# A change to a kernel

A Trainium2 kernel in raw Bass. Each change is traced through the code before it is run; then its result is given, and at the end why.

## The inputs

The reference program's inputs, by name, type and shape:

~~~text
x: float32 [6250, 256]
src: int32 [106250]
dst: int32 [106250]
edge_weight: float32 [106250]
L0_gnn_weight: float32 [256, 256]
L0_gnn_bias: float32 [256]
L1_gnn_W: float32 [256, 256]
L1_gnn_b: float32 [256]
L1_gnn_mag_w: float32 [1, 256]
L1_gnn_mag_b: float32 [1]
L1_gnn_attn_w: float32 [1, 512]
L2_gnn_W: float32 [256, 256]
L2_gnn_a: float32 [1, 512]
L3_gnn_w_neigh: float32 [256, 256]
L3_gnn_w_self: float32 [256, 256]
L3_gnn_b_self: float32 [256]
~~~

## The kernel

This version passes the check below. Parts that the changes do not touch are left out, as marked.

~~~python
from contextlib import ExitStack
import concourse.bass as bass
from concourse import mybir
P = 128
F32 = mybir.dt.float32
BF16 = mybir.dt.bfloat16
I32 = mybir.dt.int32
ALU = mybir.AluOpType
ACT = mybir.ActivationFunctionType
AX = mybir.AxisListType
N, D, E = 6250, 256, 106250
NB = -(-N // P)
TAIL = N - (NB - 1) * P
ET = -(-E // P)
EC = -(-ET // P)
W = D + 3
# ... lines 17 to 19 left out
S_REAL = ET + NB - 1
ITERS = -(-S_REAL // RING)
S = ITERS * RING
# ... lines 23 to 29 left out
ACC_BANKS = 4
SLOTS = 40
GR = 20
NG = S // GR
TURNS = S // SLOTS
BATCH = 5
HOTS = 10
CMP = 10
SUBS = GR // BATCH
OWN = 4
# ... lines 40 to 42 left out
KEEP = 8
LAST = 64
# ... lines 45 to 50 left out
def gnn_program(nc, x, src, dst, edge_weight, w0, bias0, w1, b1, mag_w, mag_b, attn_w, w2, a2,
                w_neigh, w_self, b_self, out):
    with ExitStack() as ctx:
# ... lines 54 to 56 left out
        def sem(name):
            if name not in sems:
                sems[name] = ctx.enter_context(nc.semaphore(name))
            return sems[name]
        X = sb("X", [P, NB, D])
        H = sb("H", [P, NB, W])
        A = sb("A", [P, NB, W])
        G = sb("G", [P, RING, W])
        onehot = sb("onehot", [P, RING, P])
        plain = sb("plain", [P, RING, P], BF16)
        src_tab = sb("src_tab", [P, S + RING], I32)
        dst_tab = sb("dst_tab", [P, S])
# ... lines 69 to 74 stand in the diff
        ix = sb("ix", [P, 2 * RING], I32)
        iota_node = sb("iota_node", [P, P])
        iota_part = sb("iota_part", [P, 1])
        ident = sb("ident", [P, P])
        wT = {n: sb(n, [P, 2, D]) for n in ("w0T", "w1T", "w2T", "wnT", "wsT")}
        zero_col = sb("zero_col", [P, 1])
        wide_rows = sb("wide_rows", [P, 4, D])
# ... lines 82 to 84 left out
        u_parts = wide["bb"].bitcast(BF16)
        vT = onehot[:, :, :].rearrange("p k e -> p (k e)")[:, 0:UN * D].rearrange("p (k d) -> p k d", k=UN)
        junk = G[:, 0:UN, 0:D]
# ... lines 88 to 95 left out
        x_flat = X[:, :, :].rearrange("p b d -> p (b d)")
        g2 = x_flat[:, 0:RING * W].rearrange("p (k w) -> p k w", k=RING)
        o = RING * W
        oht = x_flat[:, o:o + RING * P].rearrange("p (k e) -> p k e", k=RING)
        o += RING * P
        plain2 = x_flat[:, o:o + RING * P // 2].bitcast(BF16).rearrange("p (k e) -> p k e", k=RING)
        o += RING * P // 2
        junk0 = x_flat[:, o:o + 2 * D].rearrange("p (k d) -> p k d", k=2)
        o += 2 * D
        assert o <= NB * D
# ... lines 106 to 108 left out
        table = nc.dram_tensor("table", [NB * P, W], F32, kind="Internal").ap()
        rows_dram = nc.dram_tensor("rows_dram", [S, P], BF16, kind="Internal").ap()
# ... lines 111 to 116 stand in the diff
        turned = [psum[:, k % 4, 0:D] for k in range(UN)]
        product = [psum[:, 4 + k % 4, 0:D] for k in range(UN)]
        ncol = {}
        def col(name):
            if name not in ncol:
                ncol[name] = len(ncol)
                assert len(ncol) <= 36
            return cols[:, ncol[name], :]
        def colb(name, b):
            c = col(name)
            return c[:, bass.ds(b, 1)]
# ... lines 128 to 137 stand in the diff
        equal = g_flat[:, RSW // 2:RSW // 2 + GR * P // 2].bitcast(BF16).rearrange("p (k e) -> p k e", k=GR)
        assert RSW % 2 == 0 and RSW // 2 + GR * P // 2 <= RING * W
# ... lines 140 to 142 left out
        dst_rows = plain_flat[:, 0:2 * BATCH * P].rearrange("p (m k e) -> p m k e", m=2, k=BATCH)
        hot_t = spare[:, 0:BATCH * P].bitcast(BF16).rearrange("p (m k e) -> p m k e", m=2, k=BATCH)
# ... lines 145 to 148 left out
        assert 2 * CW <= RING * P and CW // 2 <= 5 * P
# ... lines 150 to 162 left out
        same_g = e_flat[:, 10 * GR + 6:10 * GR + 8]
# ... lines 164 to 168 left out
        iota_s = a_flat[:, EC * S:EC * S + S]
# ... lines 170 to 191 left out
        tno_i = h_flat[:, o:o + EC].bitcast(I32)
        tno = h_flat[:, o + 8:o + 8 + EC]
        prev_i = h_flat[:, o + 16:o + 16 + EC].bitcast(I32)
        prev_b = h_flat[:, o + 24:o + 24 + EC].bitcast(I32)
        last_b = h_flat[:, o + 32:o + 32 + EC].bitcast(I32)
        t_start = h_flat[:, o + 40:o + 40 + EC]
        t_end = h_flat[:, o + 48:o + 48 + EC]
        iota_i = h_flat[:, o + 64:o + 64 + S].bitcast(I32)
        o += 64 + S
        wraw = h_flat[:, o:o + 4 * 2 * D].rearrange("p (n c d) -> p n c d", n=4, c=2)
        o += 8 * D
        row_a, row_b = h_flat[0:1, o:o + S + 1], h_flat[0:1, o + S + 1:o + 2 * S + 2]
        assert o + 2 * S + 2 <= NB * W and EC * S + S <= NB * W
        FULL = (ET - 1) // P
        WHOLE = ET - 1 - FULL * P
        REST = E - (ET - 1) * P
# ... lines 208 to 213 stand in the diff
                for k in range(UN):
# ... lines 215 to 218 left out
        class Chain:
            def __init__(self, eng, name):
                self.eng, self.sem, self.n, self.turn, self.each = eng, sem(name), 0, None, 0
            def __call__(self, ins):
                ins.then_inc(self.sem, 1)
                self.n += 1
                self.eng.wait_ge(self.sem, self.n if self.turn is None else self.turn * self.each + self.n)
            def loop_begin(self, i, each):
                self.turn, self.each, self.first = i, each, self.n
# ... lines 228 to 239 stand in the diff
        def batch_in(eng, q, i, j, ahead=0):
            eng.wait_ge(sem(f"batch_in{j}"), i * (16 * BATCH) + 16 * BATCH * (q * TURNS + 1 + ahead))
        def blk(t, b, lo=0, hi=D):
            return t[:, bass.ds(b, 1), lo:hi].rearrange("p b d -> p (b d)")
        @block.sync
        def _(sp):
# ... lines 246 to 254 left out
            with nc.allow_non_contiguous_dma(reason="one number of each tile"):
# ... lines 256 to 264 left out
            sp.dma_start(wide["bb"], bias0.rearrange("(p d) -> p d", p=1).to_broadcast([P, D])).then_inc(sem("weights_in"), 16)
            for name, row in (("mag", mag_w), ("at_s", attn_w[:, 0:D]), ("at_t", attn_w[:, D:2 * D])):
                sp.dma_start(wide[name], row.to_broadcast([P, D])).then_inc(sem("vectors_in"), 16)
            sp.dma_start(mag_b_col[:, :], mag_b.rearrange("(p d) -> p d", p=1).to_broadcast([P, 1])).then_inc(sem("weights_in"), 16)
            sp.wait_ge(sem("x_padded"), 1)
            sp.dma_start(X[:, 0:NB - 1, :], x[0:(NB - 1) * P, :].rearrange("(b p) d -> p b d", p=P)).then_inc(sem("x_in"), 16)
            sp.dma_start(X[0:TAIL, NB - 1, :], x[(NB - 1) * P:N, :]).then_inc(sem("x_in"), 16)
# ... lines 272 to 274 left out
            def steps_of(first):
                return nc.values_load_multi_w_load_instructions(
                    b_tab[0:1, bass.ds(first, RING)], engines=(mybir.EngineType.SP,), min_val=0, max_val=LAST + NB - 1)[1]
            def store_sum0(i, v, k):
                out_ = sums_dram[bass.ds(block_of(sp, v), 1)]
                sp.wait_ge(sem("added"), i * RING + (ACC_BANKS + k + 1))
                sp.sem_inc(sem("sp_go"), 1)
                sp.dma_start(out_.rearrange("o p w -> (o p) w"), running[:, k % KEEP, :],
                             cond=v >> 6).then_inc(sem(f"stored{k % KEEP}"), 16)
            def store_sums0():
                with sp.Fori(0, ITERS) as i:
                    vs = steps_of(i * RING)
                    for k in range(RING):
# ... lines 288 to 315 stand in the diff
                sp.dma_start(rows_dram[c * P:c * P + n, :], rows_out[0:n, c, :]).then_inc(sem("steps_out"), 16)
                sp.dma_start(cuts_dram[c * P:c * P + n, :], cuts_out[0:n, c, 0:P + 1]).then_inc(sem("steps_out"), 16)
# ... lines 318 to 323 stand in the diff
                sp.dma_start(running[:, KEEP - 1, D:W], x[0:P, 0:W - D]).then_inc(sem("running_full"), 16)
            store_sums0()
            sp.wait_ge(sem("steps_out"), 16 * (2 * EC + 2))
            sums_back(0)
            sp.wait_ge(sem("x_padded"), 2)
# ... lines 329 to 334 stand in the diff
                    sp.dma_start(row, links_dram[n:n + 1, :]).then_inc(sem("links_in"), 16)
# ... lines 336 to 351 stand in the diff
            sp.wait_ge(sem("out_stored"), 32)
        @block.gpsimd
        def _(pool):
# ... lines 355 to 360 left out
            def gather_group(i, each, shift, slots, ix0):
                for k in range(RING):
                    if k % HALF == 0:
                        pool.wait_ge(sem("ix_ready"), i * (each // HALF) + ((shift + k) // HALF + 1))
                    pool.wait_ge(sem("slot_used"), i * each + (shift + k + 1))
                    pool.sem_inc(sem("pool_go"), 1)
                    pool.indirect_dma_start(slots[:, k, :], None, table,
# ... lines 368 to 373 stand in the diff
                    pool.indirect_dma_start(ring[:, s % SLOTS, :], None, table,
                                            bass.IndirectOffsetOnAxis(src_tab[:, s:s + 1], 0)
                                            ).then_inc(sem(f"batch_in{s // BATCH % (SLOTS // BATCH)}"), 16)
            def gathers_layer0():
                with pool.Fori(0, ITERS // 2) as i:
# ... lines 379 to 381 left out
            def stage(n, source):
                pool.wait_ge(sem("v_ready"), n + 1)
                with pool.Fori(0, OUTER) as i:
                    for k in range(UN):
                        pool.wait_ge(sem("turned_kept"), i * UN + (n * NB + k + 1))
                        pool.sem_inc(sem("pool_go"), 1)
                        pool.tensor_copy(staged[:, k, :], blk(source, i * UN + k)).then_inc(sem("staged"), 1)
            pool.wait_ge(sem("table_stored"), 16)
            gathers_layer0()
            stage(0, A)
# ... lines 392 to 405 left out
        def _(pe):
            pe.sem_inc(sem("slot_used"), 2 * RING)
            pe.sem_inc(sem("used"), SLOTS)
# ... lines 409 to 434 left out
            def transform(n, weight, bias=None):
                def turn(b, k, j):
                    pe.wait_ge(sem("staged"), j + 1)
                    pe.wait_ge(sem("turned_kept"), j + (UN - 2))
                    for c in range(2):
                        ins = pe.transpose(turned[k][:, c * P:c * P + P], staged[:, k, c * P:c * P + P], ident[:, :])
                    ins.then_inc(sem("turned"), 1)
# ... lines 442 to 456 left out
            def sum_step0(i, each, shift, slots, k):
                pe.wait_ge(sem("hot"), i * each + (shift + k + 1 + 2 * RING))
                pe.wait_ge(sem("added"), i * each + (shift + k + 1))
# ... lines 460 to 462 left out
            def sum_step(q, i, k):
                if q < 2:
                    pe.wait_ge(sem("hot_w"), i * SLOTS + (q * S + GR + k + 1))
                elif k % BATCH == 0:
                    pe.wait_ge(sem("hot_1"), i * (SLOTS // BATCH) + (k // BATCH + 1))
                    batch_in(pe, q, i, k // BATCH)
                pe.wait_ge(sem("sum_added"), i * SLOTS + (q * S + k + 1))
                pe.matmul(psum[:, k % ACC_BANKS, 0:W], hots[:, k % HOTS, :], ring[:, k, :],
                          start=True, stop=True).then_inc(sem("used"), 1)
# ... lines 472 to 478 left out
            def own_blocks(first):
                vs = nc.values_load_multi_w_load_instructions(
                    b_tab[0:1, bass.ds(first, RING)], engines=(mybir.EngineType.PE,), min_val=0, max_val=LAST + NB - 1)[1]
                return [block_of(pe, v) for v in vs]
            def own_row(i, shift, bs, k):
# ... lines 484 to 486 left out
                pe.matmul(psum[:, 4 + k % 2, 0:D + 1], oht[:, k, :], blk(H, bs[k], 0, D + 1),
                          start=True, stop=True).then_inc(sem("own_row"), 1)
            def sums_layer0():
# ... lines 490 to 493 left out
                with pe.Fori(0, ITERS // 2) as i:
# ... lines 495 to 499 left out
                            sum_step0(i, 2 * RING, g * RING, g_of[g], k)
# ... lines 501 to 516 stand in the diff
                pe.transpose(psum[0:GR, 4, 0:P], cand, ident[:, :]).then_inc(sem("scores_t"), 1)
            def turn_ends(n):
                pe.wait_ge(sem("ends"), n)
                pe.sem_inc(sem("pe_go"), 1)
                pe.transpose(psum[0:1, 5, 0:GR], run_max[:, P - 1:P], ident[0:GR, 0:GR])
                pe.transpose(psum[0:1, 5, GR:2 * GR], back_max[:, 0:1], ident[0:GR, 0:GR]).then_inc(sem("ends_t"), 1)
# ... lines 523 to 527 left out
            def turn_maxima(n):
                pe.wait_ge(sem("maxima"), n)
                pe.sem_inc(sem("pe_go"), 1)
                pe.transpose(psum[:, 7, 0:GR], run_max, ident[0:GR, 0:GR]).then_inc(sem("maxima_t"), 1)
# ... lines 532 to 535 left out
            def softmax_sums():
# ... lines 537 to 545 left out
                def turn(i, last):
                    for h in range(2):
                        on = not (last and h)
                        n = i * 2 + (h + 2)
                        for k in range(GR):
                            sum_step(0, i, h * GR + k)
                            if on and k == 8:
                                turn_scores(n)
                            if on and k == 10:
                                turn_ends(n)
                            if on and k == 12:
                                turn_links(n)
                            if on and k == 14:
# ... lines 559 to 568 stand in the diff
                    own_batch(1, 0, 0, m, m)
                def turn(i, last):
                    for h in range(2):
                        for k in range(GR):
                            sum_step(1, i, h * GR + k)
# ... lines 574 to 585 stand in the diff
            transform(0, wT["w0T"])
            if LAYERS > 1:
# ... lines 588 to 597 left out
        def _(act):
            chain = Chain(act, "act_step")
            def func(out_, in_, f, **kw):
                kw.setdefault("bias", zero_col[:, 0:1])
                return act.activation(out_, in_, f, **kw)
# ... lines 603 to 612 left out
            def indices(i, each, shift, half, ix0=0):
                act.wait_ge(sem("slot_used"), i * each + (shift + half * HALF + HALF))
                act.copy(ix[:, ix0 + half * HALF:ix0 + half * HALF + HALF],
                         src_tab[:, bass.ds(i * each + (shift + half * HALF), HALF)]).then_inc(sem("ix_ready"), 1)
            def weigh0(i, each, shift, k, par=0):
                act.wait_ge(sem("slot_used"), i * each + (shift + k + 1 + RING))
# ... lines 619 to 626 left out
            def weigh(q, i, t):
                if t % CMP == 0:
                    act.wait_ge(sem("equal_in"), i * (SLOTS // CMP) + (q * (S // CMP) + t // CMP + 1))
                act.wait_ge(sem("used"), i * SLOTS + (SLOTS + q * S + t + 1 - HOTS))
                func(hots[:, t % HOTS, :], equal[:, t % GR, :], ACT.Identity,
                     scale=cg[t // GR][:, t % GR:t % GR + 1]).then_inc(sem("hot_w"), 1)
            def dst_rows_in(i, first):
                act.wait_ge(sem("hot_t"), i * (2 * SUBS) + (first + 1))
                act.sem_inc(sem("act_go"), 1)
                m = first % 2
                act.dma_start(dst_rows[:, m, :, :],
                              rows_dram[bass.ds(i * SLOTS + first * BATCH, BATCH), :].rearrange("(o k) e -> o k e", o=1)
                              .to_broadcast([P, BATCH, P])).then_inc(sem(f"dst_rows{m}"), 16)
            def weighted(q):
                if q == 1:
                    act.wait_ge(sem("table_stored"), 48)
                    for first in range(SUBS):
                        dst_rows_in(0, first)
                group_coefs(q, 0, 0)
                def turn(i, last):
                    for h in range(2):
                        for k in range(GR):
                            if q == 1 and k in (0, 3, 7, 11) and not (last and h):
                                dst_rows_in(i, SUBS + h * SUBS + (0, 3, 7, 11).index(k))
# ... lines 651 to 660 stand in the diff
            def relu_norm(n):
                act.wait_ge(sem("rstd_ready"), n + 1)
                with act.Fori(0, OUTER) as i:
                    for k in range(UN):
                        b = i * UN + k
                        ins = func(blk(H, b), blk(X, b), ACT.Relu, bias=colb("nmr", b), scale=colb("rstd", b))
                    ins.then_inc(sem("h_ready"), 1)
                chain.eng.wait_ge(sem("h_ready"), OUTER * (n + 1))
            def square_sums(source, name, go, n, done):
                act.wait_ge(sem(go), n)
                with act.Fori(0, OUTER) as i:
                    for k in range(UN):
# ... lines 673 to 675 left out
                        ins = func(vT[:, k, :], blk(source, b), ACT.Square, accum_out=colb(name, b))
# ... lines 677 to 719 left out
            def node_func(n, out_, in_, f, **kw):
                act.wait_ge(sem("arg_ready"), n)
                func(out_, in_, f, **kw).then_inc(sem("value_ready"), 1)
# ... lines 723 to 778 left out
        def _(dve):
            chain = Chain(dve, "vec_step")
            ts, tt, stt = dve.tensor_scalar, dve.tensor_tensor, dve.scalar_tensor_tensor
# ... lines 782 to 794 left out
            dve.sem_inc(sem("added"), ACC_BANKS)
            dve.sem_inc(sem("hot"), 2 * RING)
            dve.sem_inc(sem("own_used"), 2)
            dve.sem_inc(sem("sum_added"), ACC_BANKS)
# ... lines 799 to 818 left out
            for c in range(EC):
                ins = ts(pick[:, c, :], iota_s, t_start[:, c:c + 1], None, ALU.is_ge)
            chain(ins)
            for c in range(EC):
                ins = stt(pick[:, c, :], iota_s, t_end[:, c:c + 1], pick[:, c, :], ALU.is_le, ALU.mult)
# ... lines 824 to 829 left out
            for h in range(2):
# ... lines 831 to 835 left out
                chain(tt(iota_s[:, a:z], iota_s[:, a:z], psum[:, 6 + h, 0:SH], ALU.subtract))
                chain(stt(dst_tab[:, a:z], iota_s[:, a:z], -float(P), psum[:, h, 0:SH], ALU.mult, ALU.add))
                chain(tt(own_out[:, a:z], own_out[:, a:z], psum[:, h, 0:SH], ALU.is_equal))
# ... lines 839 to 844 stand in the diff
            dve.sem_inc(sem("tables_kept"), 1)
            chain(ts(own_out, own_out, -1.0, BIG, ALU.add, ALU.mult))
            dve.wait_ge(sem("dst_turned"), 1)
            for c in range(EC):
# ... lines 849 to 874 left out
            def layernorm(n):
                sweep(dve, chain, lambda b, k: dve.bn_stats(out=blk(stats, b, 0, 6), in_=blk(X, b)))
# ... lines 877 to 881 left out
                chain(stt(col("t2"), col("t2"), 0.25, col("t2"), ALU.mult, ALU.mult))
                chain(stt(mv[:, :, 1], col("t1"), 1.0 / D, col("t2"), ALU.mult, ALU.add))
# ... lines 884 to 886 left out
                stt(col("nmr"), mv[:, :, 0], -1.0, col("rstd"), ALU.mult, ALU.mult).then_inc(sem("rstd_ready"), 1)
                dve.wait_ge(sem("h_ready"), OUTER * (n + 1))
            def compare(out_, first, n):
                return tt(out_, iota_node[:, :].rearrange("p (o n) -> p o n", o=1).to_broadcast([P, n, P]),
                          dst_tab[:, bass.ds(first, n)].rearrange("p (s o) -> p s o", o=1).to_broadcast([P, n, P]),
                          ALU.is_equal)
            def add_sum0(i, each, shift, k):
                dve.wait_ge(sem("slot_used"), i * each + (2 * RING + shift + k + 1))
                dve.wait_ge(sem(f"stored{k % KEEP}"), i * (each // KEEP * 16) + ((shift + k) // KEEP * 16 + 16))
# ... lines 896 to 909 stand in the diff
            def ring_in(q, i, h):
                for j in range(SUBS):
                    batch_in(dve, q, i, h % 2 * SUBS + j, h // 2)
            def guard(out_, in_, least=MIN_NORM ** 2):
                chain(ts(out_, in_, least, None, ALU.max))
# ... lines 915 to 925 left out
            def rows(source, k_scale, b):
                return ts(blk(source, b), blk(source, b), colb(k_scale, b), None, ALU.mult)
            dve.wait_ge(sem("x_in"), 32)
# ... lines 929 to 973 left out
            dve.wait_ge(sem(f"stored{KEEP - 1}"), 16)
# ... lines 975 to 989 left out
            dve.wait_ge(sem("sums_back"), 16)
# ... lines 991 to 1100 left out
            dve.wait_ge(sem("x_in"), 64)
            sweep(dve, chain, lambda b, k: stt(blk(X, b), blk(A, b), colb("t1", b), blk(X, b), ALU.mult, ALU.add))
            def best_scores(i, h):
                ring_in(0, i, h)
                at = ring[:, h % 2 * GR:h % 2 * GR + GR, :]
                chain(tt(tg, at[:, :, AUX3], not_own[:, bass.ds(i * SLOTS + h * GR, GR)], ALU.add))
                tt(cand, tg, at[:, :, AUX2], ALU.max).then_inc(sem("scores"), 1)
# ... lines 1108 to 1113 left out
            def row_links(i, h):
# ... lines 1115 to 1122 left out
                tt(link_out, back_row[:, 1:GR + 1], no_link[:, bass.ds(s0 + 1, GR)], ALU.add).then_inc(sem("links"), 1)
# ... lines 1124 to 1126 left out
            def group_maxima(i, h):
# ... lines 1128 to 1130 left out
                dve.tensor_tensor_scan(run_max[:, ::-1], cut[:, 1:P + 1][:, ::-1], back_max[:, ::-1], links[:, 1:2],
                                       ALU.add, ALU.max).then_inc(sem("maxima"), 1)
            def softmax_exponents(i, h):
                dve.wait_ge(sem("maxima_t"), i * 2 + (h + 1))
                dve.wait_ge(sem("coef_ready"), i * 2 + (h + 1))
                tt(zg[h % 2], ring[:, h % 2 * GR:h % 2 * GR + GR, AUX2], psum[:, 7, 0:GR],
                   ALU.subtract).then_inc(sem("z_ready"), 1)
            def fade_first(i, h):
                dve.wait_ge(sem("fade_t"), i * 2 + (h + 1))
                chain(stt(fade_1, psum[:, 7, P:P + 1], -1.0, is_first[:, bass.ds(i * 2 + h, 1)], ALU.add, ALU.mult))
                chain(ts(same_g[:, h:h + 1], fade_1, 1.0, same_tab[:, bass.ds(i * SLOTS + h * GR, 1)], ALU.add, ALU.mult))
            def softmax_sums():
                dve.wait_ge(sem("links_in"), 16 * 5)
                equals(0, 0, 0)
                equals(0, 0, CMP)
# ... lines 1146 to 1148 left out
                group_maxima(0, 0)
# ... lines 1150 to 1158 stand in the diff
                                equals(0, i, (h + 1) * GR)
                            if k == 6:
                                best_scores(i, h + 1)
                            if k == 8:
                                row_maxima(i, h + 1)
                            if k == 10:
                                row_links(i, h + 1)
                            if k == 12:
                                group_maxima(i, h + 1)
                            if k == 14:
# ... lines 1169 to 1184 stand in the diff
                chain(dve.tensor_copy(col("t0"), col("u")))
# ... lines 1186 to 1189 left out
                dve.sem_inc(sem("u_parts"), 1)
            def turned_hots(i, first):
                dve.wait_ge(sem(f"dst_rows{first % 2}"), i * (16 * SUBS) + 16 * (first // 2 + 1))
                dve.wait_ge(sem("own_done"), i * (2 * SUBS) + (first + 1))
                ts(hot_t[:, first % 2, :, :].rearrange("p k e -> p (k e)"),
                   dst_rows[:, first % 2, :, :].rearrange("p k e -> p (k e)"), iota_part[:, 0:1], None,
                   ALU.is_equal).then_inc(sem("hot_t"), 1)
            def leaky_exponents(i, h):
                ring_in(1, i, h)
                dve.wait_ge(sem("own_done"), i * (2 * SUBS) + (2 + SUBS * (h + 1)))
                dve.tensor_reduce(tg, psum[:, 4 + h % 2, 0:GR * OWN].rearrange("p (k c) -> p k c", c=OWN)[:, :, 0:3], AX.X,
                                  ALU.add).then_inc(sem("own_taken"), 1)
                dve.wait_ge(sem("own_taken"), i * 2 + (h + 3))
                chain(tt(tg, tg, ring[:, h % 2 * GR:h % 2 * GR + GR, AUX2], ALU.add))
                chain(ts(cand, tg, -0.2, None, ALU.mult))
                dve.wait_ge(sem("coef_ready"), i * 2 + (NG + h + 1))
                stt(zg[h % 2], tg, -1.0, cand, ALU.mult, ALU.min).then_inc(sem("z_ready"), 1)
            def scored_sums():
                for first in range(SUBS):
                    turned_hots(0, first)
                equals(1, 0, 0)
                equals(1, 0, CMP)
# ... lines 1212 to 1219 stand in the diff
                                turned_hots(i, SUBS + h * SUBS + k // 4)
                            if k == 2:
                                equals(1, i, (h + 1) * GR)
                            if k == 15:
# ... lines 1224 to 1238 stand in the diff
                    compare(hots[:, j % 2 * BATCH:j % 2 * BATCH + BATCH, :], i * SLOTS + j * BATCH,
                            BATCH).then_inc(sem("hot_1"), 1)
# ... lines 1241 to 1254 stand in the diff
                dve.sem_inc(sem("v_ready"), 1)
                scalar_func(chain.eng.tensor_copy(col("t0"), col("mag")))
                keep_products(1, lambda b, k: dve.tensor_copy(blk(H, b), product[k]))
# ... lines 1258 to 1261 left out
                chain(stt(col("t1"), col("mag"), 1.5, col("t1"), ALU.mult, ALU.mult))
# ... lines 1263 to 1271 left out
                chain(dve.memset(back_row[:, GR:GR + 1], -BIG))
                dve.wait_ge(sem("first_dst"), 1)
                chain(ts(is_first, psum[:, 7, 2 * P:2 * P + NG], iota_part[:, 0:1], None, ALU.is_equal))
                softmax_sums()
            if LAYERS > 1:
                chain(ts(col("t0"), A[:, :, AUX], 1e-10, None, ALU.add))
                chain(dve.reciprocal(col("t0"), col("t0")))
                sweep(dve, chain, lambda b, k: stt(blk(A, b), blk(A, b), colb("t0", b), blk(H, b), ALU.mult, ALU.add))
# ... lines 1280 to 1289 left out
                chain(ts(col("t4"), col("t4"), 0.95, -1.0, ALU.mult, ALU.add))
# ... lines 1291 to 1298 stand in the diff
                dve.wait_ge(sem("vectors_in"), 16 * 5)
# ... lines 1300 to 1302 left out
                dve.memset(H[:, :, AUX], 1.0)
                chain(dve.tensor_copy(H[:, :, AUX2], col("st")))
                dve.sem_inc(sem("rows_ready"), 1)
                scored_sums()
                chain(ts(tiny[:, 7:8], iota_part[:, :], float(TAIL), None, ALU.is_ge))
                chain(tt(A[:, NB - 1, AUX:AUX + 1], A[:, NB - 1, AUX:AUX + 1], tiny[:, 7:8], ALU.add))
                chain(dve.reciprocal(col("t0"), A[:, :, AUX]))
# ... lines 1310 to 1319 stand in the diff
                dve.wait_ge(sem("table_stored"), 64)
# ... lines 1321 to 1332 stand in the diff
        "L1_gnn_mag_b", "L1_gnn_attn_w", "L2_gnn_W", "L2_gnn_a", "L3_gnn_w_neigh", "L3_gnn_w_self", "L3_gnn_b_self"]
def kernel(**inputs):
# ... lines 1335 to 1339 left out
    for name in _INS:
        a = _np.ascontiguousarray(inputs[name])
        arrays[f"in_{name}"] = a
        args.append(nc.dram_tensor(f"in_{name}", a.shape, mybir.dt.from_np(a.dtype), kind="ExternalInput").ap())
    args.append(nc.dram_tensor("out_0", (N, D), F32, kind="ExternalOutput").ap())
    gnn_program(nc, *args)
    return _run(nc, [arrays], core_ids=[0]).results[0]["out_0"]
~~~

## The check

Each version is built for the chip and then run in the instruction-level simulator with its race detector on. The run must end, and the outputs must be finite and agree with the reference within bounds. A version can fail by a data race, a semaphore race, a deadlock, NaN or inf, wrong values, a read of memory that it has not written, or a refusal by the build. The simulator fills memory that was never written with NaN and refuses most reads of bytes that still belong to an earlier tile.

## Change 1, to the kernel above

~~~diff
--- before.py
+++ after.py
@@ -69,6 +69,7 @@
         w_tab = sb("w_tab", [P, S])
         misc = sb("misc", [P, S])
         b_tab = misc[0:1, 0:S].bitcast(I32)
+        block_tab = misc[64:65, 0:S].bitcast(I32)
         same_tab = sb("same_tab", [P, S])
         bias_row = {"b1": misc[32:33, 0:D], "bs": misc[32:33, D:2 * D]}
         ones_row = misc[32:33, 2 * D:2 * D + P]
@@ -111,6 +112,7 @@
         cuts_dram = nc.dram_tensor("cuts_dram", [S, P + 1], BF16, kind="Internal").ap()
         links_dram = nc.dram_tensor("links_dram", [3, CW], BF16, kind="Internal").ap()
         own_dram = nc.dram_tensor("own_dram", [P, S], F32, kind="Internal").ap()
+        x_dram = nc.dram_tensor("x_dram", [NB * P, D], F32, kind="Internal").ap()
         sums_dram = nc.dram_tensor("sums_dram", [NB, P, W], F32, kind="Internal").ap()
         psum = ctx.enter_context(nc.psum_tensor("psum", [P, 8, 512], F32))
         hot_bank = [psum[:, 6 + h, :].bitcast(BF16).rearrange("p (k e) -> p k e", k=HALF) for h in range(2)]
@@ -128,10 +130,10 @@
         a_flat = A[:, :, :].rearrange("p b w -> p (b w)")
         h_flat = H[:, :, :].rearrange("p b w -> p (b w)")
         running = a_flat[:, 0:KEEP * W].rearrange("p (k w) -> p k w", k=KEEP)
-        ring = a_flat[:, KEEP * W:(KEEP + SLOTS) * W].rearrange("p (k w) -> p k w", k=SLOTS)
-        run_max = a_flat[0:GR, (KEEP + SLOTS) * W:(KEEP + SLOTS) * W + P]
-        back_max = a_flat[0:GR, (KEEP + SLOTS) * W + P:(KEEP + SLOTS) * W + 2 * P]
-        assert (KEEP + SLOTS) * W + 2 * P <= NB * W
+        ring = x_flat[:, 0:SLOTS * W].rearrange("p (k w) -> p k w", k=SLOTS)
+        run_max = x_flat[0:GR, SLOTS * W:SLOTS * W + P]
+        back_max = x_flat[0:GR, SLOTS * W + P:SLOTS * W + 2 * P]
+        assert SLOTS * W + 2 * P <= NB * D
         g_flat = G[:, :, :].rearrange("p k w -> p (k w)")
         RSW = NG * (P + 1)
         cuts = g_flat[0:GR, 0:RSW // 2].bitcast(BF16).rearrange("p (g e) -> p g e", g=NG)
@@ -208,6 +210,10 @@
         def block_of(eng, v):
             return nc.s_assert_within(eng.snap(v & (LAST - 1)), 0, NB - 1,
                                       skip_runtime_bounds_check_because="set-up clamps the steps' blocks to NB - 1")
+        def blocks_at(engine, first, n):
+            return nc.values_load_multi_w_load_instructions(
+                block_tab[0:1, bass.ds(first, n)], engines=(engine,), min_val=0, max_val=NB - 1,
+                skip_runtime_bounds_check_because="set-up clamps the steps' blocks to NB - 1")[1]
         block = ctx.enter_context(nc.Block())
         def sweep(eng, chain, step, then=None):
             with eng.Fori(0, OUTER) as i:
@@ -228,12 +234,6 @@
             def loop_end(self, turns):
                 assert self.n - self.first == self.each, self.n - self.first
                 self.n = self.first + turns * self.each
-                self.turn = None
-            def last_turn(self, i, turns):
-                self.turn, self.first = i, self.n - turns * self.each
-                self.n = self.first
-            def last_end(self, turns):
-                self.n += turns * self.each
                 self.turn = None
         def landed(eng, i, shift, k):
             eng.wait_ge(sem(f"gathered{k + shift % (2 * RING)}"), i * 16 + 16 * (shift // (2 * RING) + 1))
@@ -288,28 +288,8 @@
                         store_sum0(i, vs[k], k)
                 for j in range(KEEP):
                     sp.wait_ge(sem(f"stored{j}"), 16 + 16 * S // KEEP)
-            def store_sum(q, i, v, k):
-                out_ = sums_dram[bass.ds(block_of(sp, v), 1)]
-                sp.wait_ge(sem("sum_added"), i * SLOTS + (q * S + ACC_BANKS + k + 1))
-                sp.sem_inc(sem("sp_go"), 1)
-                sp.dma_start(out_.rearrange("o p w -> (o p) w"), running[:, k % KEEP, :],
-                             cond=v >> 6).then_inc(sem(f"kept{k % KEEP}"), 16)
-            def store_sums(q):
-                def turn(i):
-                    for k0 in range(0, SLOTS, CMP):
-                        vs = nc.values_load_multi_w_load_instructions(
-                            b_tab[0:1, bass.ds(i * SLOTS + k0, CMP)], engines=(mybir.EngineType.SP,),
-                            min_val=0, max_val=LAST + NB - 1)[1]
-                        for k in range(k0, k0 + CMP):
-                            store_sum(q, i, vs[k - k0], k)
-                with sp.Fori(0, TURNS) as i:
-                    turn(i)
-                for j in range(KEEP):
-                    sp.wait_ge(sem(f"kept{j}"), 16 + 16 * (q + 1) * S // KEEP)
             def sums_back(n):
                 sp.dma_start(A[:, :, :], sums_dram.rearrange("b p w -> p b w")).then_inc(sem("sums_back"), 16)
-            for j in range(KEEP):
-                sp.sem_inc(sem(f"kept{j}"), 16)
             sp.wait_ge(sem("rows_kept"), 1)
             for c in range(EC):
                 n = min(P, S - c * P)
@@ -318,6 +298,12 @@
             sp.dma_start(own_dram, own_out).then_inc(sem("steps_out"), 16)
             sp.dma_start(links_dram.rearrange("(o n) s -> o n s", o=1), links_out).then_inc(sem("steps_out"), 16)
             store_table(0)
+            def keep_x(q):
+                sp.wait_ge(sem("x_ready"), q + 1)
+                sp.dma_start(x_dram.rearrange("(b p) d -> p b d", p=P), X[:, :, :]).then_inc(sem("x_kept"), 16)
+            def x_back(q):
+                sp.wait_ge(sem("used"), SLOTS + (q + 1) * S)
+                sp.dma_start(X[:, :, :], x_dram.rearrange("(b p) d -> p b d", p=P)).then_inc(sem("x_in"), 16)
             for j in range(KEEP):
                 sp.dma_start(running[:, j, 0:D], x[0:P, :]).then_inc(sem(f"stored{j}"), 16)
             with nc.allow_non_contiguous_dma(reason="three columns"):
@@ -329,6 +315,7 @@
             sp.dma_start(X[:, 0:NB - 1, :], x[0:(NB - 1) * P, :].rearrange("(b p) d -> p b d", p=P)).then_inc(sem("x_in"), 16)
             sp.dma_start(X[0:TAIL, NB - 1, :], x[(NB - 1) * P:N, :]).then_inc(sem("x_in"), 16)
             if LAYERS > 1:
+                keep_x(0)
                 store_table(1)
                 sp.dma_start(cuts, cuts_dram.rearrange("(g r) e -> r g e", r=GR)).then_inc(sem("links_in"), 16)
                 for n, row in enumerate((no_link, no_pass, no_back)):
@@ -336,16 +323,15 @@
                 sp.dma_start(not_own, own_dram).then_inc(sem("links_in"), 16)
                 for name, row in (("a_src", a2[:, 0:D]), ("a_dst", a2[:, D:2 * D])):
                     sp.dma_start(wide[name], row.to_broadcast([P, D])).then_inc(sem("vectors_in"), 16)
-                store_sums(0)
-                sums_back(1)
+                x_back(0)
             if LAYERS > 2:
+                keep_x(1)
                 store_table(2)
-                store_sums(1)
-                sums_back(2)
+                x_back(1)
             if LAYERS > 3:
+                keep_x(2)
                 store_table(3)
-                store_sums(2)
-                sums_back(3)
+                x_back(2)
             sp.wait_ge(sem("x_final"), 1)
             sp.dma_start(out[0:(NB - 1) * P, :].rearrange("(b p) d -> p b d", p=P), X[:, 0:NB - 1, :]).then_inc(sem("out_stored"), 16)
             sp.dma_start(out[(NB - 1) * P:N, :], X[0:TAIL, NB - 1, :]).then_inc(sem("out_stored"), 16)
@@ -368,6 +354,7 @@
                                             bass.IndirectOffsetOnAxis(ix[:, ix0 + k:ix0 + k + 1], 0)
                                             ).then_inc(sem(f"gathered{k + ix0}"), 16)
             def gathers(q):
+                pool.wait_ge(sem("x_kept"), 16 * (q + 1))
                 for s in range(S):
                     if s % BATCH == 0:
                         pool.wait_ge(sem("used"), q * S + s + BATCH)
@@ -501,16 +488,14 @@
                 for k in range(RING):
                     sum_step0(0, 2 * RING, S - RING, G, k)
             def own_batch(q, i, h, m, first):
-                vs = nc.values_load_multi_w_load_instructions(
-                    b_tab[0:1, bass.ds(i * SLOTS + first * BATCH, BATCH)], engines=(mybir.EngineType.PE,),
-                    min_val=0, max_val=LAST + NB - 1)[1]
+                vs = blocks_at(mybir.EngineType.PE, i * SLOTS + first * BATCH, BATCH)
                 if m == 0:
                     pe.wait_ge(sem("own_taken"), i * 2 + (first // SUBS + 1))
                 pe.wait_ge(sem("hot_t"), i * (2 * SUBS) + (first + 3))
                 for k in range(BATCH):
                     c = m * BATCH + k
                     ins = pe.matmul(psum[:, 4 + h, c * OWN:c * OWN + P], hot_t[:, first % 2, k, :],
-                                    u_parts[:, bass.ds(block_of(pe, vs[k]) * OWN, P)], start=True, stop=True)
+                                    u_parts[:, bass.ds(vs[k] * OWN, P)], start=True, stop=True)
                 ins.then_inc(sem("own_done"), 1)
             def turn_scores(n):
                 pe.wait_ge(sem("scores"), n)
@@ -559,10 +544,8 @@
                                 turn_maxima(n)
                         if on:
                             spread_fade(n)
-                with pe.Fori(0, TURNS - 1) as i:
-                    turn(i, False)
-                with pe.Fori(TURNS - 1, TURNS) as i:
-                    turn(i, True)
+                for i in range(TURNS):
+                    turn(i, i == TURNS - 1)
             def scored_sums():
                 pe.wait_ge(sem("u_parts"), 1)
                 for m in range(SUBS):
@@ -574,12 +557,10 @@
                             if not (last and h) and k in (4, 8, 12, 15):
                                 m = (4, 8, 12, 15).index(k)
                                 own_batch(1, i, 1 - h, m, SUBS + h * SUBS + m)
-                with pe.Fori(0, TURNS - 1) as i:
-                    turn(i, False)
-                with pe.Fori(TURNS - 1, TURNS) as i:
-                    turn(i, True)
+                for i in range(TURNS):
+                    turn(i, i == TURNS - 1)
             def plain_sums():
-                with pe.Fori(0, TURNS) as i:
+                for i in range(TURNS):
                     for k in range(SLOTS):
                         sum_step(2, i, k)
             sums_layer0()
@@ -651,10 +632,8 @@
                             weigh(q, i, h * GR + k)
                         if not (last and h):
                             group_coefs(q, i, h + 1)
-                with act.Fori(0, TURNS - 1) as i:
-                    turn(i, False)
-                with act.Fori(TURNS - 1, TURNS) as i:
-                    turn(i, True)
+                for i in range(TURNS):
+                    turn(i, i == TURNS - 1)
             def rstd(n):
                 act.wait_ge(sem("var_ready"), n + 1)
                 func(col("std"), mv[:, :, 1], ACT.Sqrt, bias=tiny[:, 0:1]).then_inc(sem("std_ready"), 1)
@@ -839,6 +818,7 @@
             dve.memset(same_tab[:, 0:1], 0.0)
             chain(tt(same_tab[:, 1:S], iota_s[:, 1:S], iota_s[:, 0:S - 1], ALU.is_equal))
             chain(ts(iota_s[0:1, :], iota_s[0:1, :], float(NB - 1), None, ALU.min))
+            dve.tensor_copy(block_tab, iota_s[0:1, :])
             chain(ts(b_tab[:, S - 1:S], iota_s[0:1, S - 1:S], 0.0, None, ALU.add))
             chain(ts(iota_s[0:1, :], iota_s[0:1, :], float(LAST), None, ALU.add))
             chain(stt(b_tab[:, 0:S - 1], same_tab[0:1, 1:S], -float(LAST), iota_s[0:1, 0:S - 1], ALU.mult, ALU.add))
@@ -896,14 +876,13 @@
                 dve.wait_ge(sem("added"), i * each + (ACC_BANKS + shift + k))
                 stt(running[:, k % KEEP, :], running[:, (k - 1) % KEEP, :], same_tab[:, bass.ds(i * each + (shift + k), 1)],
                     psum[:, k % ACC_BANKS, 0:W], ALU.mult, ALU.add).then_inc(sem("added"), 1)
-            def add_sum(q, i, t, same=None):
+            def add_sum(q, i, t, at, same=None):
+                dve.wait_ge(sem("sum_added"), i * SLOTS + (ACC_BANKS + q * S + t))
                 dve.wait_ge(sem("used"), i * SLOTS + (SLOTS + q * S + t + 1))
-                dve.wait_ge(sem(f"kept{t % KEEP}"), i * (SLOTS // KEEP * 16) + ((q * S + t) // KEEP * 16 + 16))
-                dve.wait_ge(sem("sum_added"), i * SLOTS + (ACC_BANKS + q * S + t))
                 if same is None:
                     same = same_tab[:, bass.ds(i * SLOTS + t, 1)]
-                stt(running[:, t % KEEP, :], running[:, (t - 1) % KEEP, :], same,
-                    psum[:, t % ACC_BANKS, 0:W], ALU.mult, ALU.add).then_inc(sem("sum_added"), 1)
+                total = blk(A, at, 0, W)
+                stt(total, total, same, psum[:, t % ACC_BANKS, 0:W], ALU.mult, ALU.add).then_inc(sem("sum_added"), 1)
             def equals(q, i, t):
                 dve.wait_ge(sem("hot_w"), i * SLOTS + (q * S + t + CMP))
                 compare(equal[:, t % GR:t % GR + CMP, :], i * SLOTS + t, CMP).then_inc(sem("equal_in"), 1)
@@ -1150,9 +1129,10 @@
                 softmax_exponents(0, 0)
                 def turn(i, last):
                     for h in range(2):
+                        at = blocks_at(mybir.EngineType.DVE, i * SLOTS + h * GR, GR)
                         fade_first(i, h)
                         for k in range(GR):
-                            add_sum(0, i, h * GR + k, same_g[:, h:h + 1] if k == 0 else None)
+                            add_sum(0, i, h * GR + k, at[k], same_g[:, h:h + 1] if k == 0 else None)
                             if last and h:
                                 continue
                             if k == 3:
@@ -1169,16 +1149,8 @@
                                 softmax_exponents(i, h + 1)
                             if k == 17:
                                 equals(0, i, (h + 1) * GR + CMP)
-                EACH = 2 * (2 + 1 + 1 + 3 + 2)
-                with dve.Fori(0, TURNS - 1) as i:
-                    chain.loop_begin(i, EACH)
-                    turn(i, False)
-                    chain.loop_end(TURNS - 1)
-                with dve.Fori(TURNS - 1, TURNS) as i:
-                    chain.last_turn(i, TURNS - 1)
-                    turn(i, True)
-                    chain.last_end(TURNS - 1)
-                dve.wait_ge(sem("sums_back"), 32)
+                for i in range(TURNS):
+                    turn(i, i == TURNS - 1)
             def split_u():
                 dve.memset(u_parts, 0.0)
                 parts = u_parts.rearrange("p (b c) -> p c b", c=OWN)[:, :, 0:NB]
@@ -1212,8 +1184,9 @@
                 leaky_exponents(0, 0)
                 def turn(i, last):
                     for h in range(2):
+                        at = blocks_at(mybir.EngineType.DVE, i * SLOTS + h * GR, GR)
                         for k in range(GR):
-                            add_sum(1, i, h * GR + k)
+                            add_sum(1, i, h * GR + k, at[k])
                             if last and h:
                                 continue
                             if k in (0, 4, 8, 12):
@@ -1224,15 +1197,8 @@
                                 leaky_exponents(i, h + 1)
                             if k == 17:
                                 equals(1, i, (h + 1) * GR + CMP)
-                with dve.Fori(0, TURNS - 1) as i:
-                    chain.loop_begin(i, 4)
-                    turn(i, False)
-                    chain.loop_end(TURNS - 1)
-                with dve.Fori(TURNS - 1, TURNS) as i:
-                    chain.last_turn(i, TURNS - 1)
-                    turn(i, True)
-                    chain.last_end(TURNS - 1)
-                dve.wait_ge(sem("sums_back"), 48)
+                for i in range(TURNS):
+                    turn(i, i == TURNS - 1)
             def plain_sums():
                 def ones(i, j):
                     dve.wait_ge(sem("used"), i * SLOTS + (SLOTS + 2 * S + (j - 1) * BATCH))
@@ -1241,14 +1207,15 @@
                 ones(0, 0)
                 def turn(i, last):
                     for t in range(SLOTS):
+                        if t % GR == 0:
+                            at = blocks_at(mybir.EngineType.DVE, i * SLOTS + t, GR)
                         if t % BATCH == 0 and not (last and t == SLOTS - BATCH):
                             ones(i, t // BATCH + 1)
-                        add_sum(2, i, t)
-                with dve.Fori(0, TURNS - 1) as i:
-                    turn(i, False)
-                with dve.Fori(TURNS - 1, TURNS) as i:
-                    turn(i, True)
+                        add_sum(2, i, t, at[t % GR])
+                for i in range(TURNS):
+                    turn(i, i == TURNS - 1)
             if LAYERS > 1:
+                dve.sem_inc(sem("x_ready"), 1)
                 layernorm(1)
                 dve.wait_ge(sem("vectors_in"), 16 * 3)
                 dots(H, lambda b: wide["mag"], "mag")
@@ -1291,8 +1258,10 @@
                 chain(tt(col("t4"), col("t4"), col("t3"), ALU.mult))
                 chain(ts(col("t4"), col("t4"), 1.0, None, ALU.add))
                 chain(tt(col("t1"), col("t1"), col("t4"), ALU.mult))
+                dve.wait_ge(sem("x_in"), 80)
                 sweep(dve, chain, lambda b, k: stt(blk(X, b), blk(A, b), colb("t1", b), blk(X, b), ALU.mult, ALU.add))
             if LAYERS > 2:
+                dve.sem_inc(sem("x_ready"), 1)
                 layernorm(2)
                 dve.sem_inc(sem("v_ready"), 1)
                 keep_products(2, lambda b, k: dve.tensor_copy(blk(H, b), product[k]))
@@ -1310,10 +1279,12 @@
                 sweep(dve, chain, lambda b, k: rows(A, "t0", b))
                 sweep(dve, chain, lambda b, k: ts(blk(H, b), blk(A, b), 0.0, None, ALU.min))
                 dve.sem_inc(sem("elu_min"), 1)
+                dve.wait_ge(sem("x_in"), 96)
                 sweep(dve, chain, lambda b, k: stt(blk(X, b), blk(A, b), 0.0, blk(X, b), ALU.max, ALU.add))
                 dve.wait_ge(sem("elu_exp"), OUTER)
                 sweep(dve, chain, lambda b, k: stt(blk(X, b), blk(H, b), -1.0, blk(X, b), ALU.add, ALU.add))
             if LAYERS > 3:
+                dve.sem_inc(sem("x_ready"), 1)
                 layernorm(3)
                 chain(dve.memset(H[:, :, AUX:W], 1.0))
                 dve.sem_inc(sem("rows_ready"), 1)
@@ -1321,12 +1292,12 @@
                 dve.sem_inc(sem("v_ready"), 1)
                 keep_products(3, lambda b, k: dve.tensor_copy(blk(H, b), product[k]))
                 plain_sums()
-                dve.wait_ge(sem("sums_back"), 64)
                 chain(ts(col("t0"), A[:, :, AUX], 1.0, None, ALU.max))
                 chain(dve.reciprocal(col("t0"), col("t0")))
                 sweep(dve, chain, lambda b, k: rows(A, "t0", b))
                 dve.sem_inc(sem("v_ready"), 1)
                 keep_products(4, lambda b, k: tt(blk(H, b), blk(H, b), product[k], ALU.add))
+                dve.wait_ge(sem("x_in"), 112)
                 sweep(dve, chain, lambda b, k: tt(blk(X, b), blk(X, b), blk(H, b), ALU.add))
             dve.sem_inc(sem("x_final"), 1)
 _INS = ["x", "src", "dst", "edge_weight", "L0_gnn_weight", "L0_gnn_bias", "L1_gnn_W", "L1_gnn_b", "L1_gnn_mag_w",
~~~

### Trace

1. The diff in order.
- `block_tab = misc[64:65, 0:S]`: new int32 row in existing SBUF. `x_dram`: new DRAM tensor.
- `ring`, `run_max` and `back_max` move from `a_flat` to `x_flat`.
- `blocks_at`: register loads from `block_tab`. `last_turn`/`last_end` go.
- `store_sum`, `store_sums`, the `kept*` semaphores and `sums_back(1..3)` go.
- `keep_x`/`x_back` are added, with `x_ready` and `x_kept`; `x_in` now climbs to 80, 96, 112.
- `gathers(q)` waits on `x_kept`. `own_batch` uses `blocks_at`. The loops over turns on PE, Activation and Vector are unrolled.
- `dve.tensor_copy(block_tab, iota_s[0:1, :])` is added between the clamp and the making of `b_tab`.
- `add_sum` accumulates straight into `blk(A, at, 0, W)`.
- The waits on `sums_back` 32, 48 and 64 go; waits on `x_in` come.

2. Sizes. NB = 49, ET = 831, W = 259, S_REAL = 879. S is a multiple of 40 (NG and TURNS divide it). `RING * W` plus the other overlays must fit X's 12544 elements, so RING is small. RING 16 or 20 both give S = 880, hence TURNS = 22, NG = 44. The new ring takes 40 × 259 = 10360, plus 256 is 10616 ≤ 12544. The assertion holds, and SBUF does not grow.

3. Is X saved before gathers overwrite it? Vector does `dve.sem_inc(sem("x_ready"), 1)` after the sweep that finishes X. SP waits `q + 1`, copies X out, and raises `x_kept` by 16. Pool waits `16 * (q + 1)` before its first gather. `layernorm` and `relu_norm` also read X, but their results feed the table that the gathers read; Vector waits on `h_ready` before raising `rows_ready`. The table wait inside the Pool stream is left out, though the gather needs it as before. The order holds on the printed lines.

4. Can `x_back` overwrite a ring still being read? It waits `used` ≥ 40 + (q+1)·880, meaning every sum matmul of the layer has completed. The last Vector read of `ring` is in `softmax_exponents`/`leaky_exponents`; it raises `z_ready`, which leads to `hot_w` and so to the last matmuls. `run_max` and `back_max` are consumed before `maxima_t`, earlier still. Vector then waits `x_in` 80 = 64 + 16, and 96 and 112 for the later layers. Those counts agree.

5. Is any wait left without an increment? The `kept*` waits leave together with their seeds. The remaining `sums_back` wait is 16, met by `sums_back(0)`. SP issues the `vectors_in` and `links_in` transfers before `x_back(0)`, so Vector is not held behind it. No cycle appears.

6. `add_sum` ordering. For q = 0, t = 0 it waits `sum_added` ≥ 4 (the seed) and `used` ≥ 41. For t = 1 it waits `sum_added` ≥ 5, so the previous in-place write has completed before A is read again. The Trainium skill's Vector page says that same-engine read-after-write needs such a semaphore, and one is there. PE's bank wait `q * S + k + 1` still guards reuse of four banks. Closed.

7. `block_tab` is written from partition 0 to partition 64, one partition each, with a float to int32 copy. It reads `iota_s` after the clamp to 48; the next write of `iota_s` comes behind a chained instruction on the in-order Vector queue. Its readers come much later. The row therefore holds blocks 0..48. Does that clamp agree with the reset flags in `same_tab`?

8. `same_tab[:, 1:S]` is computed by `is_equal` on the unclamped `iota_s`; the clamp follows it. A merge of 831 tiles with 49 blocks has 879 steps, 0..878, with step 878 on block 48. Step 879 is padding. What is `same_tab[879]`?
The old store rule answers this. `b_tab[s]` = block + 64 − 64·same[s+1] for s ≤ 878, while `b_tab[879]` has no 64 added. SP stored a sum only when `v >> 6` was nonzero. For block 48 to reach `sums_dram`, step 878 must have carried the bit, so same[879] must be 0. The padding step's unclamped block therefore differs from 48, and `NB - 1` is forced onto it only by the clamp.

9. Old behaviour at step 879: 0·previous + psum went into a rotating `running` slot with no store bit, and was discarded. New behaviour: `at` = 48 from the clamped row, `same` = 0, and
`stt(total, total, same, psum[:, t % ACC_BANKS, 0:W], ALU.mult, ALU.add)`
gives A[:, 48, :] = 0·A[:, 48, :] + psum. The finished sum of block 48 is replaced.
Does psum of the padding step hold anything useful? `dst_tab` there is dst − 128 × the unclamped block. With block 49 or more, every dst ≤ 6249 gives a negative number, so `is_equal` with `iota_node` 0..127 never matches. The one-hot is zero and psum is 0.
Does `fade_first` change the flag? It replaces only k = 0 of a group, and step 879 is k = 19 of the second group in turn 21.

10. Consequence. In layer 1, block 48 has zero sums and a zero AUX; `1e-10` is added before the reciprocal, so nodes 6144..6249 get a finite but wrong update. In layer 2 the same overwrite makes A[:, 48, AUX] zero. `tiny[:, 7:8]` adds 1 only where partition ≥ TAIL = 106. Then `chain(dve.reciprocal(col("t0"), A[:, :, AUX]))` divides by 0 on partitions 0..105, giving inf, and `rows(A, "t0", b)` multiplies 0 by inf, giving NaN. The sweeps into X come after that.

11. Other places, briefly. Other blocks are safe: their first step has same = 0 over finite A, and they are not revisited. `own_batch` at step 879 reads `u_parts` for block 48, as the clamp allowed before. The unrolled chain counts plainly with `turn` None. Twenty registers per load on Vector is not shown to exceed a limit; the allocator is not printed.

12. Weighing. No printed line gives a race, a deadlock or a refusal. The overwrite of block 48 by the padding step is certain on every schedule. It first makes layer 1 finitely wrong, then produces inf and NaN at layer 2's unguarded reciprocal. The forecast is that non-finite values are what the check meets, with plain wrong values as the alternative if the later max and min swallow the NaN.

Verdict before the run: it produces NaN or inf (chance of passing: 4 in 100).

### Result

The version failed with a data race.

~~~text
RaceCondition: Single-core race (core 0)
READ(A) without proper synchronization with prior op WRITE(A) which is DVE instruction #6540, but this READ is only synchronized with DVE instructions through #6539.
Prior Instruction I-52026 : DVE TensorScalarPtr out=[dt.float32@A_set:R[DVE_tmp_52024][[12691, 128], [1, 259]]] in=[dt.float32@A_set:R[DVE_tmp_52024][[12691, 128], [1, 259]], dt.float32@same_tab_set+879:[[880, 128], [1, 1]], dt.float32@psum_set+1536:[[4096, 128], [1, 259]]] op0=AluOpType.mult reverse0=False op1=AluOpType.add reverse1=False apply_transpose=False is_tensor_scalar_addr=False is_scalar_tensor_tensor=True is_tensor_tensor_scan=False negate_second_output=False  update:S[sum_added]++1
Current Instruction I-52027 : DVE TensorScalarPtr out=[dt.float32@cols_set+735:[[1764, 128], [1, 49]]] in=[dt.float32@A_set+256:[[12691, 128], [259, 49]], 0.0000000001] op0=AluOpType.add reverse0=False op1=AluOpType.bypass reverse1=False apply_transpose=False is_tensor_scalar_addr=False is_scalar_tensor_tensor=False is_tensor_tensor_scan=False negate_second_output=False  update:S[vec_step]++1
~~~

## Trying a fix

The prior write, I-52026, is Vector instruction #6540: `same_tab` column 879 and PSUM offset 1536, bank 3, make it layer 1's last `add_sum`. I-52027 reads 49 numbers of A from offset 256, step 259, adding 1e-10, covered only through #6539. `add_sum` waits for its predecessor; nothing waits for the last. The removed `sums_back` wait of 32 ordered that read. Layer 3 has the same gap; layer 2's chained `tiny` step likely covers its own. Each layer's reads need `sum_added` at ACC_BANKS + (q+1)·S, awaited before its first consumer. Trace steps 8 and 9 also hold: padding step 879 clears block 48. It needs flag 1, set after layer 0, because set-up derives `b_tab`'s store bit from that flag.

~~~diff
--- before.py
+++ after.py
@@ -1217,4 +1217,5 @@
             if LAYERS > 1:
                 dve.sem_inc(sem("x_ready"), 1)
+                chain(dve.memset(same_tab[:, S_REAL:S], 1.0))
                 layernorm(1)
                 dve.wait_ge(sem("vectors_in"), 16 * 3)
@@ -1242,4 +1243,5 @@
                 softmax_sums()
             if LAYERS > 1:
+                dve.wait_ge(sem("sum_added"), ACC_BANKS + S)
                 chain(ts(col("t0"), A[:, :, AUX], 1e-10, None, ALU.add))
                 chain(dve.reciprocal(col("t0"), col("t0")))
@@ -1274,4 +1276,5 @@
                 dve.sem_inc(sem("rows_ready"), 1)
                 scored_sums()
+                dve.wait_ge(sem("sum_added"), ACC_BANKS + 2 * S)
                 chain(ts(tiny[:, 7:8], iota_part[:, :], float(TAIL), None, ALU.is_ge))
                 chain(tt(A[:, NB - 1, AUX:AUX + 1], A[:, NB - 1, AUX:AUX + 1], tiny[:, 7:8], ALU.add))
@@ -1293,4 +1296,5 @@
                 keep_products(3, lambda b, k: dve.tensor_copy(blk(H, b), product[k]))
                 plain_sums()
+                dve.wait_ge(sem("sum_added"), ACC_BANKS + 3 * S)
                 chain(ts(col("t0"), A[:, :, AUX], 1.0, None, ALU.max))
                 chain(dve.reciprocal(col("t0"), col("t0")))
~~~

The seed of 4 plus 880 increments a layer gives 884, 1764 and 2644, so each wait counts exactly the last sum and cannot deadlock. With flag 1, step 879 adds a zero PSUM row to block 48 and keeps its sum; memory use is unchanged. The memset comes after layer 0, and later printed readers need only this value. Left-out readers of `same_tab`, and ordering of X in layers 2 and 3 that the first run never reached, are the remaining risks. Chance of passing: 83 in 100.

The patched version passed the check.

The pass confirms that the reported race is gone and that the outputs agree with the reference; the patched version was not run on a chip. The wait for 884 before the first read of `A[:, :, AUX]` cures that race. No run tested a hunk alone, so no run proves the need for the flag or for the waits of layers 2 and 3. "Each layer's reads need" is too wide for layer 2, where the wait for the chained `tiny` step, later on the same in-order queue, likely covers the last sum. "set after layer 0, because" asks too much: any place after `b_tab` is made meets that reason. Nothing of the change is given up.

## Why change 1 failed

The Trainium skill's Vector page gives the rule, and the message reports a breach of it: same-engine program order does not make a read after write safe without a semaphore. Before the change, the refill of A and the wait for it protected this read. Harm on a chip is unclear: that page measured stale tails directly behind a writer, but here block 48 is the last of 49 elements read.

The trace in hindsight. Step 6 went wrong by scope. It cited the same-engine rule and applied it only between successive `add_sum` calls ("one is there"), not to the read after the last one. Step 5 looked for waits left without increments, but not for reads left without waits. Tracing step 879 to its increment, 884, and seeking a Vector wait for it, or for a later Vector compute instruction, before `A[:, :, AUX]` would have shown the race. Step 12's "No printed line gives a race" is therefore false, and its forecast that the check would meet non-finite values missed, since the race was reported first. The later `x_in` 80 wait does not help: it comes after the read and rests on `used`, which counts matmuls.

Steps 8 to 10 named a second fault, the overwrite of block 48 by the padding step. The first run stopped at the race, and the patched version sets the flag, so no run shows this fault. Its arithmetic fits what is printed (S_REAL is 879, and the stride of `same_tab` in the message gives S 880). The value of RING and part of the set-up that makes the steps are left out, so the overwrite, like the NaN in layer 2, remains an inference.

To carry over. When a change replaces a DMA refill by accumulating in place, and drops the wait for that refill, take the last accumulating instruction and find a wait that covers its completion before the first read after the loop, on the same engine too. That may be a wait for its own increment, or for that of a later compute instruction on the same in-order queue.
